# A change to a kernel

A Trainium2 kernel in raw Bass. Each change is traced through the code before it is run; then its result is given, and at the end why.

## The inputs

The reference program's inputs, by name, type and shape:

~~~text
x: float32 [8, 128, 256]
ctx_2048: float32 [8, 128, 256]
L0_attn_Wq: float32 [256, 256]
L0_attn_Wk: float32 [256, 256]
L0_attn_Wv: float32 [256, 256]
L0_attn_Wo: float32 [256, 256]
L0_xattn_ssm_kernel: float32 [16, 256]
L0_xattn_D: float32 [16]
L0_ffn_gate_W_packed: int32 [2048, 128]
L0_ffn_gate_scales: float32 [2048, 8]
L0_ffn_up_W_packed: int32 [2048, 128]
L0_ffn_up_scales: float32 [2048, 8]
L0_ffn_down_W_packed: int32 [256, 1024]
L0_ffn_down_scales: float32 [256, 64]
~~~

## The kernel

This version passes the check below. Parts that the changes do not touch are left out, as marked.

~~~python
from contextlib import ExitStack
import concourse.bass as bass
from concourse import mybir
F32, F16, BF16, I32 = mybir.dt.float32, mybir.dt.float16, mybir.dt.bfloat16, mybir.dt.int32
ACT = mybir.ActivationFunctionType
ALU = mybir.AluOpType
AX = mybir.AxisListType
P = 128
B = 8
D = 256
CHUNKS = D // P
H = 16
DH = D // H
HD = 8
# ... lines 15 to 19 left out
RW = 4
# ... lines 21 to 23 left out
NEG = -1.0e30
# ... lines 25 to 30 left out
def build(nc, x_d, ctx_d, wqkv_d, wo_d, ker_d, skip_d, gu_scale_d, down_scale_d, codes_d, out_d):
    scr = nc.dram_tensor("qk_scratch", (2, 2, H, 3, DH, HALF), F16, kind="Internal").ap()
    ctx = ExitStack()
    with ctx:
        def sb(name, shape, dt=F32):
            return ctx.enter_context(nc.sbuf_tensor(name, shape, dt))
        def sem(name):
            return ctx.enter_context(nc.semaphore(name))
        def view(ap, dims, offset=0):
            return bass.AP(ap.tensor, ap.offset + offset, [list(ap.ap[0])] + [list(d) for d in dims])
        X = sb("X", [P, B, D])
        XN = sb("XN", [P, B, D])
        xTh = sb("xTh", [P, CHUNKS, B * P], F16)
        xTl = sb("xTl", [P, CHUNKS, B * P], F16)
# ... lines 45 to 65 left out
        QK = sb("QK", [P, 2, H // 2, B * P], F16)
# ... lines 67 to 72 left out
        IR = 4
        ih = late[:, 5120:6144].bitcast(F16).rearrange("p (r t) -> p r t", r=IR)
        il = late[:, 6144:7168].bitcast(F16).rearrange("p (r t) -> p r t", r=IR)
        vaug = sb("vaug", [P, B, H, 32])
# ... lines 77 to 82 left out
        pvs = sb("pvs", [P, 2, 512])
        tail = sb("tail", [P, H, DH + 1])
        num = sb("num", [P, H, DH + 1])
        rec = sb("rec", [P, H])
        o_sb = sb("o_sb", [P, 2, D])
        oT = sb("oT", [P, 2, CHUNKS, P])
        qx = sb("qx", [P, 2, 2 * H, 12])
        R = sb("R", [P, 2, 2 * H, HD])
# ... lines 91 to 99 left out
        mp = sb("mp", [P, 2, 112], BF16)
        mT = sb("mT", [112, 2, P], BF16)
        em = sb("em", [P, 4, H])
        ident = sb("ident", [P, P])
        anti = sb("anti", [P, P])
        identb = sb("identb", [P, P], BF16)
# ... lines 106 to 111 stand in the diff
        skip = sb("skip", [P, H])
        bank = [ctx.enter_context(nc.psum_tensor(f"bank{i}", [P, 512], F32)) for i in range(8)]
        s_x = [sem(f"s_xin{pr}") for pr in range(4)]
        s_w = [sem(f"s_w{c}") for c in "qkvo"]
        s_skip = sem("s_skip")
# ... lines 117 to 119 left out
        s_const = sem("s_const")
        s_zero = sem("s_zero")
        s_st = [sem(f"s_st{n}") for n in range(3)]
        s_mv = [sem(f"s_mv{n}") for n in range(3)]
        s_rstd = [sem(f"s_rstd{n}") for n in range(3)]
        s_xn = [sem(f"s_xn{n}") for n in range(3)]
# ... lines 126 to 131 left out
        s_pack = [[sem(f"s_pack{g}{k}") for k in range(2)] for g in range(2)]
# ... lines 133 to 136 left out
        s_s, s_max = sem("s_s"), sem("s_max")
        s_mch = sem("s_mch")
        s_em = sem("s_em")
        s_mpt = sem("s_mpt")
        s_mt = sem("s_mt")
        s_stt = sem("s_stt")
        s_exp, s_pv = sem("s_exp"), sem("s_pv")
        s_pvs, s_tok, s_suf = sem("s_pvs"), sem("s_tok"), sem("s_suf")
        s_och = sem("s_och")
        s_ot, s_ott, s_proj, s_x1 = sem("s_ot"), sem("s_ott"), sem("s_proj"), sem("s_x1")
        s_qt, s_qx, s_z, s_r = sem("s_qt"), sem("s_qx"), sem("s_z"), sem("s_r")
        s_rt, s_x2 = sem("s_rt"), sem("s_x2")
        s_yt, s_yth, s_ytl = sem("s_yt"), sem("s_yth"), sem("s_ytl")
        s_code = [sem(f"s_code{r}") for r in range(2)]
        s_bits = sem("s_bits")
        s_w32, s_ffh, s_ffl = sem("s_w32"), sem("s_ffh"), sem("s_ffl")
        s_g, s_u, s_sq, s_poly, s_th = sem("s_g"), sem("s_u"), sem("s_sq"), sem("s_poly"), sem("s_th")
        s_gel, s_act, s_ih, s_il, s_down = sem("s_gel"), sem("s_act"), sem("s_ih"), sem("s_il"), sem("s_down")
        s_il_last = sem("s_il_last")
        s_fin, s_out = sem("s_fin"), sem("s_out")
# ... lines 157 to 171 stand in the diff
        last_of = {j: u for u, (j, _, _) in enumerate(ORDER)}
        def early_units(t):
            return [u for u, tick in enumerate(UNIT_TICKS) if tick == t]
        def early_decode(t, at):
            return [j for j in range(EARLY) if DECODE[j] + at == t]
        def late_decode(u, at):
# ... lines 178 to 188 stand in the diff
            return bank[2 + (2 * h + lc) % 4] if h < CONV_EARLY else bank[6 + lc]
        def head_group(g):
            return g % 2, [4 * (g // 2) + j for j in range(4)]
        @block.sync
        def _(sp):
# ... lines 194 to 208 left out
            for g in range(2):
                sp.dma_start(T[:, 8 * g:8 * g + 8, :],
                             bass.AP(ker_d.tensor, ker_d.offset + 1 + 8 * g * 384,
                                     [[1, P], [384, 8], [1, D]])).then_inc(s_toep[g], 16)
            sp.dma_start(wo[:, :, :], wo_d.rearrange("(c p) n -> p c n", p=P)).then_inc(s_w[3], 16)
            for g in range(2):
# ... lines 215 to 220 left out
                for k in range(2):
                    sp.wait_ge(s_scr[2 * g + k], 96 if k == 0 else 64)
                    for par in range(2):
                        for two in range(2):
                            first = 1 if k == 0 and two else 0
                            src = scr[g, k, par::2, first:first + 2].rearrange("h s d t -> (s d) h t")
                            rows = 64 * par + 32 * two
                            sp.dma_start(QK[rows:rows + 32, k, :, HALF * g:HALF * g + HALF],
                                         src).then_inc(s_pack[g][k], 16)
            def load_codes(j):
# ... lines 231 to 240 left out
                sp.dma_start(scales[:, r, 512:768], bass.AP(
                    down_scale_d.tensor, down_scale_d.offset + j * 8 * D,
                    [[D, 8], [0, 16], [1, D]])).then_inc(s_code[r], 16)
            for j in range(STEPS):
                load_codes(j)
            for b in range(0, B, 2):
                sp.wait_ge(s_fin, b + 2)
                sp.dma_start(out_d[b:b + 2].rearrange("b t d -> t b d"), XN[:, b:b + 2, :]).then_inc(s_out, 16)
            sp.wait_ge(s_out, 16 * B // 2)
        @block.gpsimd
        def _(pool):
            g_ = nc.gpsimd
            z = [0]
            def own(ins):
                z[0] += 1
                ins.then_inc(s_zero, 1)
                pool.wait_ge(s_zero, z[0])
            own(g_.memset(ident[:, :], 0.0))
            g_.affine_select(out=ident[:, :], in_=ident[:, :], compare_op=ALU.not_equal, fill=1.0, base=0,
                             pattern=[[-1, P]], channel_multiplier=1).then_inc(s_const, 1)
            own(g_.memset(anti[:, :], 0.0))
            g_.affine_select(out=anti[:, :], in_=anti[:, :], compare_op=ALU.not_equal, fill=1.0,
                             base=-(P - 1), pattern=[[1, P]], channel_multiplier=1).then_inc(s_const, 1)
            own(g_.memset(nhalf[:, :], -0.5))
            def rstds(ln, n0, n):
                own(g_.tensor_scalar(veps[:, n0:n0 + n], mv[:, n0:n0 + n, 1], EPS, None, ALU.add))
                if ln == 0:
                    g_.tensor_tensor(rstd[:, n0:n0 + n], veps[:, n0:n0 + n], nhalf[:, n0:n0 + n],
                                     ALU.pow).then_inc(s_rstd[ln], n)
                else:
                    own(g_.tensor_tensor(rstd[:, n0:n0 + n], veps[:, n0:n0 + n], nhalf[:, n0:n0 + n], ALU.pow))
                    g_.tensor_scalar(shift[:, n0:n0 + 1], mv[:, n0:n0 + 1, 0], rstd[:, n0:n0 + 1], -1.0,
                                     ALU.mult, ALU.mult).then_inc(s_rstd[ln], 1)
            for n0, n in ((0, 2), (2, 2), (4, 4)):
                pool.wait_ge(s_mv[0], n0 + n)
                rstds(0, n0, n)
                if n0 == 2:
                    g_.memset(vaug[:, :, :, DH:DH + 1], 1.0).then_inc(s_const, 1)
                    g_.memset(vaug[:, :, :, DH + 1:32], 0.0).then_inc(s_const, 1)
            for m, sign in ((maskb, 1), (mask_t, -1)):
# ... lines 281 to 286 stand in the diff
                             pattern=[[-1, P]], channel_multiplier=1).then_inc(s_const, 1)
            def products(h):
                m = 1
                if h >= KVR:
                    for lc in range(2):
                        pool.wait_ge(s_y[lc], h - KVR + 1)
                a = kx[:, m, :, h, :]
                g_.tensor_tensor(
                    view(KV[:, h % KVR, m, :], [[40, B], [8, NPAIR], [1, HD]]),
                    view(a, [[12 * H, B], [0, NPAIR], [1, HD]]),
                    view(a, [[12 * H, B], [1, NPAIR], [1, HD]]), ALU.mult).then_inc(s_kv[1], 1)
# ... lines 298 to 300 left out
            own(g_.memset(later[:, :], 1.0))
            g_.affine_select(out=later[:, :], in_=later[:, :], compare_op=ALU.is_gt, fill=0.0, base=0,
                             pattern=[[-1, P]], channel_multiplier=1).then_inc(s_const, 1)
            own(g_.memset(guard[:, :], 0.0))
            own(g_.affine_select(out=guard[:, :], in_=guard[:, :], compare_op=ALU.not_equal, fill=NEG,
                                 base=-(P - 1), pattern=[[0, 1]], channel_multiplier=1))
            own(g_.memset(sel_row[:, :], 0.0))
            for first in (0, 16, 32, 64, 80, 96):
                own(g_.affine_select(out=sel_row[:, :], in_=sel_row[:, :], compare_op=ALU.not_equal, fill=-1.0,
                                     base=-first, pattern=[[-1, H]], channel_multiplier=1))
            g_.memset(mp[:, 1, 48:64], 0.0).then_inc(s_const, 1)
            def split_max(b):
                r = b % 2
                pool.wait_ge(s_max, 4 * b + 4)
                if b >= 2:
                    pool.wait_ge(s_em, b - 1)
                g_.tensor_scalar(mm[:, r, :], mx[:, r, :], guard[:, 0:1], None, ALU.max).then_inc(s_mch, 1)
                pool.wait_ge(s_mch, 5 * b + 1)
                if b >= 2:
                    pool.wait_ge(s_mpt, b - 1)
# ... lines 321 to 332 left out
            def conv_products(b, lc):
# ... lines 334 to 341 left out
                g_.tensor_tensor(view(Z[:, r], [[16 * NSLOT, H], [8, NPAIR], [1, HD]], slots),
                                 view(early, [[80 * B, H], [8, NPAIR], [1, HD]], convolved),
                                 view(qx[:, r], [[24, H], [1, NPAIR], [1, HD]], q), ALU.mult).then_inc(s_z, 1)
                g_.tensor_tensor(view(Z[:, r], [[16 * NSLOT, H], [HD + 1, 3], [1, HD]], slots + 8 * NPAIR + 1),
                                 view(early, [[80 * B, H], [8, 3], [1, HD]], convolved + 8),
                                 view(qx[:, r], [[24, H], [0, 3], [1, HD]], q), ALU.mult).then_inc(s_z, 1)
            def decode_scale(j, nib):
# ... lines 349 to 355 left out
                g_.tensor_tensor(W32[:, nib, :], view(bits[:, :].bitcast(F16), [[2, 768]], nib),
                                 scales[:, j % 2, :], ALU.mult).then_inc(s_w32, 1)
            def act_lo(u):
# ... lines 359 to 361 left out
                g_.tensor_tensor(il[:, u % IR], act[:, u % 2], ih[:, u % IR], ALU.subtract).then_inc(s_il, 1)
            for h in range(KVR, CONV_EARLY + CONV_RATE):
                products(h)
            for t in range(TICKS):
                for h in conv_heads(t + 1):
                    if h >= KVR:
                        products(h)
                for b in batch(t, T_MIX):
                    conv_products(b, 0)
                for j in early_decode(t, 2):
                    decode_scale(j, 1)
                for b in batch(t, T_SPLIT):
                    split_max(b)
                if t == T_ZERO:
# ... lines 376 to 381 stand in the diff
                for u in early_units(t):
                    if u >= 1:
# ... lines 384 to 392 stand in the diff
                for nib in range(2):
                    for j in late_decode(u, 1 + nib):
                        decode_scale(j, nib)
                act_lo(u)
        @block.scalar
        def _(sc):
            s_ = nc.scalar
            def weight_hi(w):
                sc.wait_ge(s_w[w], 16)
                s_.activation(wqkvh[:, :, w, :], wqkv32[:, :, w, :], ACT.Copy).then_inc(s_wh, 1)
            def x_hi(g):
                for pr in range(2 * g, 2 * g + 2):
                    sc.wait_ge(s_xt, pr + 1)
                    s_.activation(xTh[:, :, 256 * pr:256 * pr + 256].rearrange("p c (b t) -> p b c t", b=2),
                                  bank[pr % 2][:, :].rearrange("p (b c t) -> p b c t", b=2, c=2),
                                  ACT.Copy).then_inc(s_xth, 1)
            def q_hi(g):
                for n in range(4):
                    sc.wait_ge(s_qk, 4 * g + n + 1)
                    s_.activation(nat[:, g, n // 2, n % 2, 0, :], bank[2 + n][:, :],
                                  ACT.Copy).then_inc(s_qkh, 1)
            def v_out(g):
                for b in range(4 * g, 4 * g + 4):
                    sc.wait_ge(s_v, b + 1)
                    s_.activation(vaug[:, b, :, 0:DH],
                                  bank[6 + b % 2][:, 0:D].rearrange("p (h d) -> p h d", h=H),
                                  ACT.Copy).then_inc(s_vs, 1)
# ... lines 420 to 428 left out
            sc.wait_ge(s_const, 8)
            s_.activation(sel[:, :, :], view(sel_row[:, :], [[1, H], [0, P]]), ACT.Copy).then_inc(s_sel, 1)
            def conv_out(h, lc):
                if h == STAGING_HEAD and lc == 0:
                    sc.wait_ge(s_wl, 3)
                    for g in range(2):
                        for k in range(2):
                            sc.wait_ge(s_scr[2 * g + k], 96 if k == 0 else 64)
                sc.wait_ge(s_y[lc], h + 1)
                s_.activation(Ys[:, h, lc],
                              conv_bank(h, lc)[:, 0:320].rearrange("p (b k) -> p b k", b=B),
                              ACT.Copy).then_inc(s_ys[lc], 1)
            def exp_max(b):
                sc.wait_ge(s_mch, 5 * b + 1)
                if b >= 4:
                    sc.wait_ge(s_och, 4 * (b - 4) + 1)
                s_.activation(em[:, b % 4, :], mm[:, b % 2, :], ACT.Exp, scale=-SCALE).then_inc(s_em, 1)
            def probs(b, g):
                n = 4 * b + g
                sc.wait_ge(s_stt, n + 1)
                if n >= PR:
                    sc.wait_ge(s_pv, n - PR + 1)
                s_.activation(PT[:, n % PR].rearrange("p a b -> p (a b)"), bank[2 + n % 2][:, :],
                              ACT.Exp, scale=SCALE).then_inc(s_exp, 1)
            def pv_out(b):
                sc.wait_ge(s_pv, 4 * b + 4)
                if b >= 2:
                    sc.wait_ge(s_tok, b - 1)
                s_.activation(pvs[:, b % 2, :], bank[4 + b % 2][:, :], ACT.Copy).then_inc(s_pvs, 1)
            def w_hi_step(j):
                sc.wait_ge(s_w32, 2 * (j + 1))
                if j == 2:
                    sc.wait_ge(s_suf, B)
                    sc.wait_ge(s_pv, 4 * B)
                if j >= RW:
                    sc.wait_ge(s_down, last_of[j - RW] + 1)
                s_.activation(Wh[j % RW], W32[:, :, :], ACT.Copy, scale=DECODE_GAIN).then_inc(s_ffh, 1)
            def act_hi(u):
                sc.wait_ge(s_act, u + 1)
                if u >= IR:
                    sc.wait_ge(s_down, u - IR + 1)
                s_.activation(ih[:, u % IR], act[:, u % 2], ACT.Copy).then_inc(s_ih, 1)
            def unit(u):
                sc.wait_ge(s_g, u + 1)
                if u >= 2:
                    sc.wait_ge(s_poly, u - 1)
                s_.activation(sq[:, u % 2], bank[2 * (u % 2)][:, :], ACT.Square).then_inc(s_sq, 1)
                if u >= 1:
                    act_hi(u - 1)
                sc.wait_ge(s_poly, u + 1)
                if u >= 2:
                    sc.wait_ge(s_gel, u - 1)
                s_.activation(th[:, u % 2], poly[:, u % 2], ACT.Tanh, scale=TANH_SCALE).then_inc(s_th, 1)
            def ln_apply(ln, b):
                sc.wait_ge(s_x1 if ln == 1 else s_x2, b + 1)
                sc.wait_ge(s_rstd[ln], b + 1)
                s_.activation(XN[:, b, :], X[:, b, :], ACT.Identity, bias=shift[:, b:b + 1],
                              scale=rstd[:, b:b + 1]).then_inc(s_xn[ln], 1)
            for h in range(CONV_EARLY):
# ... lines 488 to 512 stand in the diff
                    if b >= 2:
# ... lines 514 to 538 stand in the diff
                unit(u)
                for j in late_decode(u, 3):
                    w_hi_step(j)
            act_hi(UNITS - 1)
        @block.vector
        def _(ve):
            v_ = nc.vector
            def ln_stats(ln, b):
                v_.bn_stats(out=stats[:, b, :], in_=X[:, b, :]).then_inc(s_st[ln], 1)
                ve.wait_ge(s_st[ln], b + 1)
                v_.bn_aggr(out=mv[:, b, :], in_=stats[:, b, :]).then_inc(s_mv[ln], 1)
            def ln_apply(ln, b, n):
                ve.wait_ge(s_rstd[ln], n)
                v_.tensor_scalar(XN[:, b, :], X[:, b, :], mv[:, b, 0:1], rstd[:, b:b + 1],
                                 ALU.subtract, ALU.mult).then_inc(s_xn[ln], 1)
            def x_lo(pr):
                ve.wait_ge(s_xth, pr + 1)
                v_.tensor_tensor(xTl[:, :, 256 * pr:256 * pr + 256].rearrange("p c (b t) -> p b c t", b=2),
                                 bank[pr % 2][:, :].rearrange("p (b c t) -> p b c t", b=2, c=2),
                                 xTh[:, :, 256 * pr:256 * pr + 256].rearrange("p c (b t) -> p b c t", b=2),
                                 ALU.subtract).then_inc(s_xtl, 1)
            def weight_lo(w):
                ve.wait_ge(s_wh, w + 1)
                v_.tensor_tensor(wqkvl[:, :, w, :], wqkv32[:, :, w, :], wqkvh[:, :, w, :],
                                 ALU.subtract).then_inc(s_wl, 1)
            for b in range(4):
                if b % 2 == 0:
                    ve.wait_ge(s_x[b // 2], 16)
# ... lines 567 to 573 left out
            ve.wait_ge(s_x[2], 16)
# ... lines 575 to 646 left out
            def codes_join(j):
# ... lines 648 to 650 left out
                ve.wait_ge(s_bits, 4 * j + 3)
                v_.tensor_tensor(bits[:, :], bits[:, :], codes[:, r, :], ALU.bitwise_or).then_inc(s_bits, 1)
            def w_lo(j):
                ve.wait_ge(s_ffh, j + 1)
                v_.scalar_tensor_tensor(out=Wl[j % RW].rearrange("p a b -> p (a b)"),
                                        in0=W32[:, :, :].rearrange("p a b -> p (a b)"), scalar=DECODE_GAIN,
                                        in1=Wh[j % RW].rearrange("p a b -> p (a b)"),
                                        op0=ALU.mult, op1=ALU.subtract).then_inc(s_ffl, 1)
            def sum_slots(b, half):
                ve.wait_ge(s_z, 4 * b + 2 * half + 2)
                if half == 0 and b >= 2:
                    ve.wait_ge(s_rt, b - 1)
                v_.tensor_reduce(R[:, b % 2, H * half:H * half + H],
                                 view(Z[:, b % 2], [[16 * NSLOT, H], [1, HD], [8, NSLOT]], 8 * NSLOT * half),
                                 AX.X, ALU.add).then_inc(s_r, 1)
            def poly_step(u):
                ve.wait_ge(s_sq, u + 1)
                if u >= 2:
                    ve.wait_ge(s_th, u - 1)
                v_.scalar_tensor_tensor(out=poly[:, u % 2], in0=sq[:, u % 2], scalar=GATE_K,
                                        in1=bank[2 * (u % 2)][:, :], op0=ALU.add, op1=ALU.mult).then_inc(s_poly, 1)
            def gate_up(u):
                ve.wait_ge(s_th, u + 1)
                v_.scalar_tensor_tensor(out=gel[:, u % 2], in0=th[:, u % 2], scalar=1.0,
                                        in1=bank[2 * (u % 2)][:, :], op0=ALU.add, op1=ALU.mult).then_inc(s_gel, 1)
                ve.wait_ge(s_gel, u + 1)
                ve.wait_ge(s_u, u + 1)
                if u >= 2:
                    ve.wait_ge(s_il, u - 1)
                v_.scalar_tensor_tensor(out=act[:, u % 2], in0=bank[2 * (u % 2) + 1][:, :], scalar=UP_SCALE,
                                        in1=gel[:, u % 2], op0=ALU.mult, op1=ALU.mult).then_inc(s_act, 1)
            for t in range(TICKS):
                for h in conv_heads(t + 1):
                    if h >= KVR:
                        products(h)
                for b, g in group(t, T_SCORES):
                    group_max(b, g)
# ... lines 688 to 702 stand in the diff
                    ve.wait_ge(s_proj, b + 1)
# ... lines 704 to 709 stand in the diff
                for j in early_decode(t, 0):
                    codes_split(j)
                    codes_join(j)
                for j in early_decode(t, 3):
                    w_lo(j)
# ... lines 715 to 723 left out
            ve.wait_ge(s_ih, UNITS)
            v_.tensor_tensor(il[:, (UNITS - 1) % IR], act[:, (UNITS - 1) % 2], ih[:, (UNITS - 1) % IR],
                             ALU.subtract).then_inc(s_il_last, 1)
            for b in range(B):
                if b in (0, 4, 6):
                    ve.wait_ge(s_down, UNITS - 1 + b // 4 + b // 6)
                v_.scalar_tensor_tensor(out=XN[:, b, :], in0=bank[4 + b // 2][:, D * (b % 2):D * (b % 2) + D],
# ... lines 731 to 733 left out
        def _(pe):
            t_ = nc.tensor
            mmul = t_.matmul
            pe.wait_ge(s_const, 1)
            def transpose_x(g):
                for pr in range(2 * g, 2 * g + 2):
                    for b in (2 * pr, 2 * pr + 1):
                        pe.wait_ge(s_xn[0], b + 1)
                        if pr >= 2 and b % 2 == 0:
                            pe.wait_ge(s_xtl, pr - 1)
                        for c in range(2):
                            last = t_.transpose(bank[pr % 2][:, 256 * (b % 2) + P * c:256 * (b % 2) + P * c + P],
# ... lines 746 to 782 left out
            def take(n, last_reader, count):
                pe.wait_ge(*reader[n])
                reader[n] = (last_reader, count)
            def convolve(h, lc):
                if h >= CONV_EARLY:
                    take(6 + lc, s_ys[lc], h + 1)
# ... lines 789 to 791 left out
                if lc == 0:
                    pe.wait_ge(s_tdiag, h + 1)
                    pe.wait_ge(s_kv[0], h + 1)
                    mmul(out, T[:, h, 0:P], KV[:, h % KVR, 0, :], start=True, stop=True).then_inc(s_y[0], 1)
                else:
                    mmul(out, T[:, h, P:2 * P], KV[:, h % KVR, 0, :], start=True, stop=False)
                    pe.wait_ge(s_kv[1], h + 1)
                    mmul(out, T[:, h, 0:P], KV[:, h % KVR, 1, :], start=False, stop=True).then_inc(s_y[1], 1)
# ... lines 800 to 844 stand in the diff
                if g == 0:
                    if b == 0:
                        pe.wait_ge(s_vs, B)
                        pe.wait_ge(s_const, 8)
                    if b >= 2:
                        pe.wait_ge(s_och, 4 * (b - 2) + 2)
                for j in range(4):
                    last = mmul(bank[4 + b % 2][32 * j:32 * j + 32, P * g:P * g + P], vaug[:, b, 4 * g + j, :],
                                PT[:, n % PR, j, :], start=True, stop=True)
                last.then_inc(s_pv, 1)
            def gate_and_up(u):
                j, nib, g = ORDER[u]
                if u == 0:
                    pe.wait_ge(s_max, 4 * B)
                    pe.wait_ge(s_exp, 4 * B)
                if (j, nib) == (0, 0):
                    pe.wait_ge(s_ytl, 4 * g + 4)
                pe.wait_ge(s_ffl, j + 1)
                for w, (out, signal) in enumerate(((bank[2 * (u % 2)], s_g), (bank[2 * (u % 2) + 1], s_u))):
                    if u >= 2:
                        pe.wait_ge(s_gel if w == 0 else s_act, u - 1)
                    col = slice(256 * w + P * nib, 256 * w + P * nib + P)
                    three(out[:, :],
                          lambda c: Wh[j % RW][:, c, col], lambda c: Wl[j % RW][:, c, col],
                          lambda c: xTh[:, c, HALF * g:HALF * g + HALF],
                          lambda c: xTl[:, c, HALF * g:HALF * g + HALF], range(2)).then_inc(signal, 1)
            def down(u):
                j, nib, g = ORDER[u]
                if (j, nib) == (0, 0):
                    if g == 0:
                        pe.wait_ge(s_och, 4 * B)
                    else:
                        pe.wait_ge(s_x1, B)
                        pe.wait_ge(s_qx, 2 * B)
                        pe.wait_ge(s_ytl, B)
# ... lines 880 to 883 left out
                for tt in range(4):
                    b = 4 * g + tt
                    out = bank[4 + b // 2][:, D * (b % 2):D * (b % 2) + D]
                    t = slice(P * tt, P * tt + P)
                    for n, (a, w) in enumerate(((ih, Wh), (ih, Wl), (il, Wh))):
                        last = mmul(out, a[:, u % IR, t], w[j % RW][:, nib, 512:768],
                                    start=((j, nib) == (0, 0) and tt % 2 == 0 and n == 0),
                                    stop=((j, nib) == (STEPS - 1, 1) and n == 2),
                                    skip_group_check=True)
# ... lines 893 to 901 stand in the diff
                    pe.wait_ge(s_r, 2 * b + 2)
                    pe.wait_ge(s_x1, b + 1)
                    mmul(bank[6][:, 0:D], ident[:, :], X[:, b, :], start=True, stop=False, skip_group_check=True)
                    for c in range(2):
                        last = mmul(bank[6][:, P * c:P * c + P],
# ... lines 907 to 917 stand in the diff
                    for c in range(2):
# ... lines 919 to 939 stand in the diff
                    if b == 0:
                        pe.wait_ge(s_w[3], 16)
                    for c in range(2):
# ... lines 943 to 968 stand in the diff
            down(UNITS - 2)
            down(UNITS - 1)
def kernel(x, ctx_2048, L0_attn_Wq, L0_attn_Wk, L0_attn_Wv, L0_attn_Wo, L0_xattn_ssm_kernel, L0_xattn_D,
           L0_ffn_gate_W_packed, L0_ffn_gate_scales, L0_ffn_up_W_packed, L0_ffn_up_scales,
           L0_ffn_down_W_packed, L0_ffn_down_scales):
# ... lines 974 to 978 left out
    def regroup(a, axis):
        a = arr(a)
        a = np.moveaxis(a, axis, 0)
        a = a.reshape(2, 4, 2, DH, D).transpose(0, 2, 1, 3, 4).reshape(D, D)
        return np.moveaxis(a, 0, axis)
    keys = arr(ctx_2048).transpose(2, 0, 1).reshape(2, P, B, H, HD)[:, ::-1]
# ... lines 985 to 989 left out
    def by_step(rows):
        k = rows.shape[1]
        return rows.reshape(STEPS, P, 2, k).transpose(0, 3, 2, 1).reshape(STEPS, k, 2 * P)
# ... lines 993 to 1009 left out
~~~

## The check

Each version is built for the chip and then run in the instruction-level simulator with its race detector on. The run must end, and the outputs must be finite and agree with the reference within bounds. A version can fail by a data race, a semaphore race, a deadlock, NaN or inf, wrong values, a read of memory that it has not written, or a refusal by the build. The simulator fills memory that was never written with NaN and refuses most reads of bytes that still belong to an earlier tile. The race detector takes semaphore waits and drains, with what follows from them, as order. Queue order serves between TensorE's matmuls and transposes, except in the row-tile case below; on another engine it does not order a compute instruction's write after an earlier compute instruction's read, whatever the distance. It also counts as data races, when nothing orders them, two engines on one PSUM bank and 32-partition quadrant, reads included; two matmuls from different row tiles of one tiling mode into one bank and quadrant; and two Pool instructions in which different Q7 cores both read or both write the same 16 partitions, the cores being counted from each operand's start partition. A wait on an engine's compute instruction covers its earlier compute instructions. Most reads of SBUF or PSUM bytes last written under another tensor's name are refused, padding included.

## Change 1, to the kernel above

~~~diff
--- before.py
+++ after.py
@@ -106,6 +106,9 @@
         later = sb("later", [P, P])
         maskb = sb("maskb", [P, P], BF16)
         mask_t = sb("mask_t", [P, P], BF16)
+        swapb = sb("swapb", [P, P], BF16)
+        maskw = sb("maskw", [P, P], BF16)
+        maskw_t = sb("maskw_t", [P, P], BF16)
         sel = sb("sel", [112, H, P], BF16)
         sel_row = sb("sel_row", [112, H], BF16)
         guard = sb("guard", [P, 1])
@@ -157,15 +160,15 @@
         block = ctx.enter_context(nc.Block())
         (T_SCORES, T_SPLIT, T_MPT, T_ST, T_ATT, T_PVOUT, T_TOK, T_NORM, T_OT, T_PROJ, T_LN2, T_RSTD2, T_APPLY2,
          T_QT, T_MIX, T_MIX2, T_SUM, T_SUM2, T_RT, T_LN3, T_RSTD3, T_APPLY3, T_YT) = (
-            0, 4, 5, 6, 8, 11, 12, 12, 14, 15, 15, 16, 17, 20, 21, 21, 23, 24, 26, 26, 27, 28, 30)
+            0, 2, 3, 4, 5, 6, 7, 7, 8, 8, 8, 9, 9, 10, 11, 11, 12, 12, 13, 13, 14, 14, 15)
         CONV_EARLY = 6
-        CONV_RATE = 1
-        UNIT_TICKS = (43, 45, 48, 49, 51, 52, 57, 62)
+        CONV_RATE = 2
+        UNIT_TICKS = (22, 23, 24, 25, 26, 27, 28, 29)
         EARLY = len(UNIT_TICKS) // 2
-        T_ZERO = 14
-        DECODE = (14, 17, 37, 42)
+        T_ZERO = 7
+        DECODE = (7, 9, 19, 21)
         DECODE_AHEAD = 7
-        TICKS = max(4 * (B - 1) + T_YT, UNIT_TICKS[-1],
+        TICKS = max(2 * (B - 1) + T_YT, UNIT_TICKS[-1],
                     DECODE[EARLY - 1] + 3) + 1
         ORDER = ([(j, n, g) for g in range(2) for j in range(EARLY) for n in range(2)]
                  + [(j, n, g) for j in range(EARLY, STEPS) for n in range(2) for g in range(2)])
@@ -178,11 +181,13 @@
             j, rest = divmod(u - at + DECODE_AHEAD, 4)
             return [j] if rest == 0 and EARLY <= j < STEPS else []
         def batch(t, at):
-            b, r = divmod(t - at, 4)
+            b, r = divmod(t - at, 2)
             return [b] if r == 0 and 0 <= b < B else []
+        def pair_of_groups(t, at):
+            n = t - at
+            return [divmod(n, 2)] if 0 <= n < 2 * B else []
         def group(t, at):
-            n = t - at
-            return [divmod(n, 4)] if 0 <= n < 4 * B else []
+            return [(b, 2 * p + par) for b, p in pair_of_groups(t, at) for par in range(2)]
         def conv_heads(t):
             return [h for h in range(CONV_EARLY + CONV_RATE * t, CONV_EARLY + CONV_RATE * (t + 1)) if h < H]
         def conv_bank(h, lc):
@@ -281,6 +286,15 @@
                 own(g_.memset(m[:, :], 0.0))
                 own(g_.affine_select(out=m[:, :], in_=m[:, :], compare_op=ALU.is_ge, fill=NEG, base=0,
                                      pattern=[[-sign, P]], channel_multiplier=sign))
+            for m, sign in ((maskw, 1), (maskw_t, -1)):
+                own(g_.memset(m[:, :], 0.0))
+                for half, base in ((slice(0, 64), 64), (slice(64, P), 0)):
+                    own(g_.affine_select(out=m[half, :], in_=m[half, :], compare_op=ALU.is_ge, fill=NEG,
+                                         base=sign * base, pattern=[[-sign, P]], channel_multiplier=sign))
+            own(g_.memset(swapb[:, :], 0.0))
+            for base in (-64, 64):
+                own(g_.affine_select(out=swapb[:, :], in_=swapb[:, :], compare_op=ALU.not_equal, fill=1.0,
+                                     base=base, pattern=[[-1, P]], channel_multiplier=1))
             g_.memset(mp[:, 0, 48:64], 0.0).then_inc(s_const, 1)
             own(g_.memset(identb[:, :], 0.0))
             g_.affine_select(out=identb[:, :], in_=identb[:, :], compare_op=ALU.not_equal, fill=1.0, base=0,
@@ -376,6 +390,9 @@
                     for lc in range(2):
                         pool.wait_ge(s_y[lc], H)
                     own(g_.memset(Z, 0.0))
+                for b in batch(t, T_RSTD2):
+                    pool.wait_ge(s_mv[1], b + 1)
+                    rstds(1, b, 1)
                 for b in batch(t, T_RSTD3):
                     pool.wait_ge(s_mv[2], b + 1)
                     rstds(2, b, 1)
@@ -384,9 +401,6 @@
                         act_lo(u - 1)
                 for j in early_decode(t, 1):
                     decode_scale(j, 0)
-                for b in batch(t, T_RSTD2):
-                    pool.wait_ge(s_mv[1], b + 1)
-                    rstds(1, b, 1)
                 for b in batch(t, T_MIX2):
                     conv_products(b, 1)
             for u in range(2 * EARLY - 1, UNITS - 1):
@@ -488,25 +502,22 @@
                 for lc in range(2):
                     conv_out(h, lc)
             for t in range(TICKS):
+                for b, g in group(t, T_ST):
+                    probs(b, g)
+                for b in batch(t, T_PVOUT):
+                    pv_out(b)
+                for h in conv_heads(t):
+                    conv_out(h, 0)
+                    conv_out(h, 1)
                 for b in batch(t, T_LN3):
                     sc.wait_ge(s_rt, b + 1)
                     s_.activation(X[:, b, :], bank[6][:, 0:D], ACT.Copy).then_inc(s_x2, 1)
-                for b in batch(t, T_QT):
-                    sc.wait_ge(s_qt, b + 1)
+                for b in batch(t, T_OT):
+                    sc.wait_ge(s_ot, b + 1)
                     if b >= 2:
-                        sc.wait_ge(s_z, 4 * (b - 2) + 4)
-                    s_.activation(view(qx[:, b % 2], [[12, 2], [24, H], [1, 4]], 8),
-                                  view(bank[7][:, :], [[P, 2], [8, H], [1, 4]]),
-                                  ACT.Copy).then_inc(s_qx, 1)
-                    s_.activation(view(qx[:, b % 2], [[12, 2], [24, H], [1, HD]]),
-                                  view(bank[7][:, :], [[P, 2], [8, H], [1, HD]]),
-                                  ACT.Copy).then_inc(s_qx, 1)
-                for h in conv_heads(t):
-                    conv_out(h, 0)
-                for h in conv_heads(t):
-                    conv_out(h, 1)
-                for u in early_units(t):
-                    unit(u)
+                        sc.wait_ge(s_proj, b - 1)
+                    s_.activation(oT[:, b % 2], bank[7][:, 0:D].rearrange("p (c t) -> p c t", c=2),
+                                  ACT.Copy).then_inc(s_ott, 1)
                 for b in batch(t, T_MPT):
                     exp_max(b)
                     sc.wait_ge(s_mpt, b + 1)
@@ -514,25 +525,27 @@
                         sc.wait_ge(s_stt, 4 * (b - 2) + 4)
                     s_.activation(mT[:, b % 2, :], bank[7][:, 0:64].bitcast(BF16)[0:112, :],
                                   ACT.Copy).then_inc(s_mt, 1)
-                for b in batch(t, T_OT):
-                    sc.wait_ge(s_ot, b + 1)
+                for b in batch(t, T_QT):
+                    sc.wait_ge(s_qt, b + 1)
                     if b >= 2:
-                        sc.wait_ge(s_proj, b - 1)
-                    s_.activation(oT[:, b % 2], bank[7][:, 0:D].rearrange("p (c t) -> p c t", c=2),
-                                  ACT.Copy).then_inc(s_ott, 1)
+                        sc.wait_ge(s_z, 4 * (b - 2) + 4)
+                    s_.activation(view(qx[:, b % 2], [[12, 2], [24, H], [1, 4]], 8),
+                                  view(bank[6][:, :], [[P, 2], [8, H], [1, 4]]),
+                                  ACT.Copy).then_inc(s_qx, 1)
+                    s_.activation(view(qx[:, b % 2], [[12, 2], [24, H], [1, HD]]),
+                                  view(bank[6][:, :], [[P, 2], [8, H], [1, HD]]),
+                                  ACT.Copy).then_inc(s_qx, 1)
                 for b in batch(t, T_YT):
                     sc.wait_ge(s_yt, b + 1)
                     s_.activation(xTh[:, :, P * b:P * b + P],
-                                  bank[6][:, 0:D].rearrange("p (c t) -> p c t", c=2),
+                                  bank[7][:, 0:D].rearrange("p (c t) -> p c t", c=2),
                                   ACT.Copy).then_inc(s_yth, 1)
                 for b in batch(t, T_APPLY3):
                     ln_apply(2, b)
                 for b in batch(t, T_APPLY2):
                     ln_apply(1, b)
-                for b, g in group(t, T_ST):
-                    probs(b, g)
-                for b in batch(t, T_PVOUT):
-                    pv_out(b)
+                for u in early_units(t):
+                    unit(u)
                 for j in early_decode(t, 2):
                     w_hi_step(j)
             for u in range(2 * EARLY, UNITS):
@@ -688,15 +701,10 @@
                 for b in batch(t, T_LN3):
                     ve.wait_ge(s_x2, b + 1)
                     ln_stats(2, b)
-                for b in batch(t, T_YT):
-                    ve.wait_ge(s_yth, b + 1)
-                    v_.tensor_tensor(xTl[:, :, P * b:P * b + P],
-                                     bank[6][:, 0:D].rearrange("p (c t) -> p c t", c=2),
-                                     xTh[:, :, P * b:P * b + P], ALU.subtract).then_inc(s_ytl, 1)
+                for b in batch(t, T_SUM):
+                    sum_slots(b, 0)
                 for b in batch(t, T_SUM2):
                     sum_slots(b, 1)
-                for b in batch(t, T_SUM):
-                    sum_slots(b, 0)
                 for b in batch(t, T_NORM):
                     normalise(b)
                 for b in batch(t, T_LN2):
@@ -704,6 +712,11 @@
                     v_.tensor_tensor(X[:, b, :], X[:, b, :], bank[7][:, 0:D], ALU.add).then_inc(s_x1, 1)
                     ve.wait_ge(s_x1, b + 1)
                     ln_stats(1, b)
+                for b in batch(t, T_YT):
+                    ve.wait_ge(s_yth, b + 1)
+                    v_.tensor_tensor(xTl[:, :, P * b:P * b + P],
+                                     bank[7][:, 0:D].rearrange("p (c t) -> p c t", c=2),
+                                     xTh[:, :, P * b:P * b + P], ALU.subtract).then_inc(s_ytl, 1)
                 for u in early_units(t):
                     poly_step(u)
                     gate_up(u)
@@ -800,45 +813,56 @@
             for h in range(CONV_EARLY):
                 for lc in range(2):
                     convolve(h, lc)
-            def scores(b, g):
-                n = 4 * b + g
-                if n < 2:
+            def causal(banks, mask, swapped, full):
+                half = [slice(0, 64), slice(64, P)]
+                for k in (full, 1 - full):
+                    width = P if k == full else 64
+                    first = 64 if k == 1 and width == 64 else 0
+                    for par in range(2):
+                        rows = half[par]
+                        pick, m = (identb, mask) if par == k else (swapb, swapped)
+                        mmul(view(banks[par][:, :], [[P, 4], [1, width]], first), pick[rows, :],
+                             view(m[rows, first:first + width], [[0, 4], [1, width]]),
+                             start=(k == full), stop=False, skip_group_check=True)
+            def scores(b, p):
+                n = 4 * b + 2 * p
+                if n == 0:
                     pe.wait_ge(s_xtl, 4)
+                    pe.wait_ge(s_const, 6)
                 else:
-                    pe.wait_ge(s_max, n - 1)
-                if n == 0:
-                    pe.wait_ge(s_const, 6)
-                par, pairs = head_group(g)
-                out = bank[n % 2]
-                mmul(out[:, :], identb[:, :], view(maskb[:, :], [[0, 4], [1, P]]), start=True, stop=False,
-                     skip_group_check=True)
-                rows = slice(64 * par, 64 * par + 64)
-                for j, pair in enumerate(pairs):
-                    last = mmul(out[:, P * j:P * j + P], QK[rows, 0, pair, P * b:P * b + P],
-                                QK[rows, 1, pair, P * b:P * b + P], start=False, stop=(j == 3),
-                                skip_group_check=True)
-                last.then_inc(s_s, 1)
-            def scores_t(b, g):
-                n = 4 * b + g
+                    pe.wait_ge(s_max, n)
+                causal(bank[0:2], maskb, maskw, 0)
+                for j in range(4):
+                    for par in range(2):
+                        pair = 4 * p + j
+                        rows = slice(64 * par, 64 * par + 64)
+                        last = mmul(bank[par][:, P * j:P * j + P], QK[rows, 0, pair, P * b:P * b + P],
+                                    QK[rows, 1, pair, P * b:P * b + P], start=False, stop=(j == 3),
+                                    skip_group_check=True)
+                        if j == 3:
+                            last.then_inc(s_s, 1)
+            def scores_t(b, p):
+                n = 4 * b + 2 * p
                 if n == 0:
                     for lc in range(2):
                         pe.wait_ge(s_ys[lc], CONV_EARLY)
                     pe.wait_ge(s_sel, 1)
-                if n >= 2:
-                    pe.wait_ge(s_exp, n - 1)
-                par, pairs = head_group(g)
-                out = bank[2 + n % 2]
-                rows = slice(64 * par, 64 * par + 64)
-                mrows = slice(64 * par, 64 * par + 48)
-                mmul(out[:, :], identb[:, :], view(mask_t[:, :], [[0, 4], [1, P]]), start=True, stop=False,
-                     skip_group_check=True)
-                for j, pair in enumerate(pairs):
-                    o = out[:, P * j:P * j + P]
-                    mmul(o, sel[mrows, 4 * g + j, :], mT[mrows, b % 2, :], start=False, stop=False,
-                         skip_group_check=True)
-                    last = mmul(o, QK[rows, 1, pair, P * b:P * b + P], QK[rows, 0, pair, P * b:P * b + P],
-                                start=False, stop=(j == 3), skip_group_check=True)
-                last.then_inc(s_stt, 1)
+                else:
+                    pe.wait_ge(s_exp, n)
+                causal(bank[2:4], mask_t, maskw_t, 1)
+                for j in range(4):
+                    pair = 4 * p + j
+                    for par in range(2):
+                        mrows = slice(64 * par, 64 * par + 48)
+                        mmul(bank[2 + par][:, P * j:P * j + P], sel[mrows, 4 * (2 * p + par) + j, :],
+                             mT[mrows, b % 2, :], start=False, stop=False, skip_group_check=True)
+                    for par in range(2):
+                        rows = slice(64 * par, 64 * par + 64)
+                        last = mmul(bank[2 + par][:, P * j:P * j + P], QK[rows, 1, pair, P * b:P * b + P],
+                                    QK[rows, 0, pair, P * b:P * b + P], start=False, stop=(j == 3),
+                                    skip_group_check=True)
+                        if j == 3:
+                            last.then_inc(s_stt, 1)
             def attend(b, g):
                 n = 4 * b + g
                 pe.wait_ge(s_exp, n + 1)
@@ -893,9 +917,19 @@
                     if tt == 3 or tt == 1 and u == UNITS - 1:
                         last.then_inc(s_down, 1)
             for t in range(TICKS):
+                for b, p in pair_of_groups(t, T_SCORES):
+                    if p == 0 and b % 4 == 0:
+                        for k in range(2):
+                            pe.wait_ge(s_pack[b // 4][k], 64)
+                    scores(b, p)
+                for b, p in pair_of_groups(t, T_ST):
+                    if p == 0:
+                        pe.wait_ge(s_mt, b + 1)
+                    scores_t(b, p)
+                for b, g in group(t, T_ATT):
+                    attend(b, g)
                 for h in conv_heads(t):
                     convolve(h, 0)
-                for h in conv_heads(t):
                     convolve(h, 1)
                 for b in batch(t, T_RT):
                     take(6, s_x2, b + 1)
@@ -907,11 +941,6 @@
                                     R[:, b % 2, H * c:H * c + H, :].rearrange("p h i -> p (h i)"),
                                     ident[:, :], start=False, stop=(c == 1), skip_group_check=True)
                     last.then_inc(s_rt, 1)
-                for b, g in group(t, T_SCORES):
-                    if g == 0 and b % 4 == 0:
-                        for k in range(2):
-                            pe.wait_ge(s_pack[b // 4][k], 64)
-                    scores(b, g)
                 for b in batch(t, T_OT):
                     take(7, s_ott, b + 1)
                     pe.wait_ge(s_och, 4 * b + 4)
@@ -919,21 +948,26 @@
                         last = t_.transpose(bank[7][:, P * c:P * c + P], o_sb[:, b % 2, P * c:P * c + P],
                                             ident[:, :])
                     last.then_inc(s_ot, 1)
-                for b, g in group(t, T_ST):
-                    if g == 0:
-                        pe.wait_ge(s_mt, b + 1)
-                    scores_t(b, g)
                 for b in batch(t, T_MPT):
                     take(7, s_mt, b + 1)
                     pe.wait_ge(s_mch, 5 * b + 5)
                     t_.transpose(bank[7][:, 0:64].bitcast(BF16)[0:112, :], mp[:, b % 2, :],
                                  identb[:, :]).then_inc(s_mpt, 1)
                 for b in batch(t, T_QT):
-                    take(7, s_qx, 2 * b + 2)
+                    take(6, s_qx, 2 * b + 2)
                     pe.wait_ge(s_xn[1], b + 1)
                     for c in range(2):
-                        last = t_.transpose(bank[7][:, P * c:P * c + P], XN[:, b, P * c:P * c + P], ident[:, :])
+                        last = t_.transpose(bank[6][:, P * c:P * c + P], XN[:, b, P * c:P * c + P], ident[:, :])
                     last.then_inc(s_qt, 1)
+                for b in batch(t, T_TOK):
+                    pe.wait_ge(s_pvs, b + 1)
+                    for g in range(4):
+                        last = t_.transpose(bank[4 + b % 2][:, P * g:P * g + P], pvs[:, b % 2, P * g:P * g + P],
+                                            ident[:, :])
+                    last.then_inc(s_tok, 1)
+                    take(6, s_och, 4 * b + 1)
+                    mmul(bank[6][:, 0:272], later[:, :], vaug[:, b, :, 0:DH + 1],
+                         start=True, stop=True).then_inc(s_suf, 1)
                 for b in batch(t, T_PROJ):
                     take(7, s_x1, b + 1)
                     pe.wait_ge(s_ott, b + 1)
@@ -943,26 +977,15 @@
                         last = mmul(bank[7][:, 0:D], oT[:, b % 2, c, :], wo[:, c, :], start=(c == 0), stop=(c == 1))
                     last.then_inc(s_proj, 1)
                 for b in batch(t, T_YT):
-                    take(6, s_ytl, b + 1)
+                    take(7, s_ytl, b + 1)
                     pe.wait_ge(s_xn[2], b + 1)
                     for c in range(2):
-                        last = t_.transpose(bank[6][:, P * c:P * c + P], XN[:, b, c::2], ident[:, :])
+                        last = t_.transpose(bank[7][:, P * c:P * c + P], XN[:, b, c::2], ident[:, :])
                     last.then_inc(s_yt, 1)
-                for b in batch(t, T_TOK):
-                    pe.wait_ge(s_pvs, b + 1)
-                    for g in range(4):
-                        last = t_.transpose(bank[4 + b % 2][:, P * g:P * g + P], pvs[:, b % 2, P * g:P * g + P],
-                                            ident[:, :])
-                    last.then_inc(s_tok, 1)
-                    take(6, s_och, 4 * b + 1)
-                    mmul(bank[6][:, 0:272], later[:, :], vaug[:, b, :, 0:DH + 1],
-                         start=True, stop=True).then_inc(s_suf, 1)
                 for u in early_units(t):
                     gate_and_up(u)
                     if u >= 2:
                         down(u - 2)
-                for b, g in group(t, T_ATT):
-                    attend(b, g)
             for u in range(2 * EARLY, UNITS):
                 gate_and_up(u)
                 down(u - 2)
~~~

### Trace

1. The diff, hunk by hunk.
- SBUF: new `swapb`, `maskw`, `maskw_t`, each `[P, P]` BF16, 768 bytes per partition together.
- Timetable: batch period 4 to 2, `CONV_RATE` 1 to 2, new `T_*`, `UNIT_TICKS`, `T_ZERO`, `DECODE`.
- Helpers: `batch` divides by 2; `pair_of_groups` is new; `group` yields two groups a tick.
- Pool: builds the three constants; the `T_RSTD2` loop moves up.
- ACT: stages reordered; q is read from bank 6, y from bank 7.
- DVE: sums reordered; the y residue comes later, from bank 7.
- PE: `causal`, paired `scores` and `scores_t` on banks 0-3; stages reordered; QT takes bank 6, YT bank 7.

2. Are the constants written before PE reads them? Every new memset and `affine_select` is inside `own`, which waits on `s_zero`. Increments of `s_const` run ident 1, anti 2, vaug 3 and 4, `mp` row 0 5, `identb` 6. The `identb` increment comes after the new `own` calls, so `pe.wait_ge(s_const, 6)` covers all three tensors. The `slice(64, P)` selects start at 64, so their Q7 cores differ from those of the memset; the wait in `own` separates them. Closed.

3. Are the mask values right? `maskb` keeps p - t >= 0. With partitions counted from the operand's start, `maskw[64:128]` with base 0 holds rows 0..63 of that mask and `maskw[0:64]` with base 64 holds rows 64..127. For `maskw_t`, base -64 on the low half gives t - (q + 64) >= 0, row q + 64 of `mask_t`. `swapb` has ones at |p - t| = 64, from bases -64 and 64. The count from the operand's start is not printed as a rule for `affine_select`; the Trainium skill does not say. That remains a small doubt.

4. `causal(bank[0:2], maskb, maskw, 0)`: k = 0 has width 128 and `first` 0; k = 1 has width 64 and `first` 64. Output rows 64..127 are masked only at t > p >= 64, so width 64 suffices. For `full` = 1, k = 1 has full width and k = 0 has width 64 at 0, right for t < p < 64. For par = 1, k = 0, `swapb[64:128]` sends rows 64..127 of `maskw` to outputs 0..63. Other output rows get 0 times a finite NEG, which is 0. The first matmul per bank has `start=True` and covers 128 partitions by 512 columns; the rest accumulate. The values hold.

5. Do two row tiles meet in one bank? In `causal`, rows `half[par]` write `banks[par]`. In `scores`, rows 64*par write `bank[par]`. In `scores_t`, both `mrows` and `rows` of par write `bank[2 + par]`. Each bank has one row tile for the whole group. Mask, selector and product matmuls of one bank therefore also keep queue order. Closed.

6. Reuse: `scores` waits `s_max` >= 4b+2p, all earlier maxima, before writing either bank; for b = 3, p = 1 that is 14. `scores_t` waits `s_exp` >= 4b+2p likewise. The increments at j = 3 go par 0, then par 1, matching n and n + 1 and bank 2 + n % 2 in `probs`. Could par 1's increment meet the wait meant for par 0? The Trainium skill's TensorE page reports that matmuls of different tiles complete in program order, and the check says that a wait on an engine's compute instruction covers its earlier compute instructions. A detector stricter across row tiles would be the danger; the printed rules do not show that for semaphores.

7. Timetable, tick 0: PE waits `s_pack[0]`, does scores(0,0), then heads 6 and 7. DVE and Pool form products 8 and 9 first; these wait only on convolutions, and PE's tick 0 needs no maximum. Rate 2 finishes heads 14 and 15 at tick 4. Does scores_t(0,0) at tick 4 overwrite live convolution banks? It waits `s_ys` at 6 for both lc, so banks 2-5 are clear. T_ZERO at 7 waits `s_y` = H. No cycle.

8. Even tick 10: PE does scores(5,0), scores_t(3,0), attend(2,2), attend(2,3), OT(1), QT(0), PROJ(1). scores(5,0) needs `s_max` 20, from ticks 8 and 9. scores_t(3,0) needs `s_mt` 4, ACT tick 9, after split_max(3) in Pool tick 8. QT(0) takes bank 6 after `s_och` 5, normalise(1), tick 9; its `s_xn[1]` comes from APPLY2(0), ACT tick 9, after RSTD2(0), Pool tick 9, after LN2(0), DVE tick 8. PROJ waits `s_ott` 2, which ACT gives without needing PROJ(1). Closed.

9. Odd tick 21: PE does RT(4), TOK(7), YT(3). RT(4) waits `s_r` 10 from tick 20; ACT copies bank 6 and raises `s_x2`; TOK's `take(6, ...)` waits for that; normalise(7) follows. YT(3) uses bank 7, whose last reader is `s_x1` of PROJ(6), or the MPT copy in ticks that have one; ACT serves MPT before YT. w_hi_step(2), last on ACT, needs `s_suf` 8 and `s_pv` 32; TOK(7) does not need it. Closed.

10. Bank 6 order: convolve lc 0, then QT on even ticks, RT and suffix on odd ones, each through `take`. Bank 7: convolve lc 1, OT, PROJ, MPT, YT, each through `take`. DVE's second y read follows `s_yth`, and `take` records `s_ytl`. At the end `down` for g = 1 waits `s_x1`, `s_qx` and `s_ytl` at their totals. Bank 6's last reader is now RT(7)'s copy, `s_x2` 8: is that wait missing? PE's YT(7) waited `s_xn[2]` 8, and ln_apply(2,7) waited `s_x2` 8, so it follows.

11. Decode: W32 of step 0 is written at ticks 8 and 9, `w_hi` at 9, `w_lo` at 10; decode_scale(1,0) is last on Pool in tick 10, and DVE's tick 10 needs nothing after it. Step 3: codes 21, scale 22 and 23, `w_lo` 24; unit 6 is at 28. Unit 0 at tick 22 needs `s_ytl` 4, YT(3) at 21. down(0) at tick 24 needs `s_och` 32, tick 21, and act_lo(0), tick 23. TICKS = max(29, 29, 24) + 1 = 30, so YT(7) at 29 runs. EARLY stays 4 and the late decode is unchanged.

12. Rings: Z and qx repeat every two batches; conv_products(b) at 2b+11 comes after sums of b-2 at 2b+8, and ACT's `qx` write waits `s_z`. `em` repeats every four: 2b+11 against normalise at 2b+7, with the `s_och` wait. XN and X rewrites follow the chain `s_qt`, `s_qx`, `s_z`, `s_r`, `s_rt`, `s_x2`. Does moving RSTD2 disturb anything? It still waits `s_mv[1]`. The waits of `normalise`, `codes_split` and the start of `conv_products`, and the aliases of the late buffers, are left out, as is a full space total.

13. No printed fault is found. The riskiest new access is the pair of row tiles running together; it is closed by `banks[par]` with `rows = half[par]`, and reuse by `pe.wait_ge(s_max, n)` and `pe.wait_ge(s_exp, n)`. Remaining doubts are the partition base in `affine_select`, increments across row tiles and omitted alias waits. The forecast is a pass.

Verdict before the run: it passes the check (chance of passing: 75 in 100).

### Result

The version passed the check. It also gave the right result on a Trainium2 chip.

## Why change 1 passed

A near version failed with a data race:

~~~text
PsumBankConflict: PSUM bank conflict (core 0): PE WRITE(bank1) and the earlier PE WRITE(bank1) both use PSUM bank 1, partitions 0-31, and nothing orders them: the earlier instruction is PE instruction #132 and engine PE is only synchronized with PE instructions through #124. PSUM collision: two Tensor Engine matmuls from different row tiles (stationary operands at SBUF partitions 64 and 0, tiling mode 64x128) write the same PSUM bank quadrant (partitions 0-127 and 0-127) without ordering. The PE array runs different row tiles of one tiling mode concurrently; on trn2 this is NRT error 1004 (PSUM_COLLISION) at 4 or more fp32 columns per matmul and silently wrong sums at 1-2 columns.
[cut]
~~~

From that version to this one (the hunks that bear on the fault; 9 others are left out):

~~~diff
--- before.py
+++ after.py
@@ -107,4 +107,7 @@
         maskb = sb("maskb", [P, P], BF16)
         mask_t = sb("mask_t", [P, P], BF16)
+        swapb = sb("swapb", [P, P], BF16)
+        maskw = sb("maskw", [P, P], BF16)
+        maskw_t = sb("maskw_t", [P, P], BF16)
         sel = sb("sel", [112, H, P], BF16)
         sel_row = sb("sel_row", [112, H], BF16)
@@ -284,4 +287,13 @@
                 own(g_.affine_select(out=m[:, :], in_=m[:, :], compare_op=ALU.is_ge, fill=NEG, base=0,
                                      pattern=[[-sign, P]], channel_multiplier=sign))
+            for m, sign in ((maskw, 1), (maskw_t, -1)):
+                own(g_.memset(m[:, :], 0.0))
+                for half, base in ((slice(0, 64), 64), (slice(64, P), 0)):
+                    own(g_.affine_select(out=m[half, :], in_=m[half, :], compare_op=ALU.is_ge, fill=NEG,
+                                         base=sign * base, pattern=[[-sign, P]], channel_multiplier=sign))
+            own(g_.memset(swapb[:, :], 0.0))
+            for base in (-64, 64):
+                own(g_.affine_select(out=swapb[:, :], in_=swapb[:, :], compare_op=ALU.not_equal, fill=1.0,
+                                     base=base, pattern=[[-1, P]], channel_multiplier=1))
             g_.memset(mp[:, 0, 48:64], 0.0).then_inc(s_const, 1)
             own(g_.memset(identb[:, :], 0.0))
@@ -802,12 +814,15 @@
                 for lc in range(2):
                     convolve(h, lc)
-            def causal(banks, mask, full):
-                half = [slice(0, 64), slice(64, 128)]
-                for par, k in ((full, full), (1 - full, 1 - full), (1 - full, full), (full, 1 - full)):
+            def causal(banks, mask, swapped, full):
+                half = [slice(0, 64), slice(64, P)]
+                for k in (full, 1 - full):
                     width = P if k == full else 64
                     first = 64 if k == 1 and width == 64 else 0
-                    mmul(view(banks[par][:, :], [[P, 4], [1, width]], first), identb[half[k], :],
-                         view(mask[half[k], first:first + width], [[0, 4], [1, width]]),
-                         start=(par == k), stop=False, skip_group_check=True)
+                    for par in range(2):
+                        rows = half[par]
+                        pick, m = (identb, mask) if par == k else (swapb, swapped)
+                        mmul(view(banks[par][:, :], [[P, 4], [1, width]], first), pick[rows, :],
+                             view(m[rows, first:first + width], [[0, 4], [1, width]]),
+                             start=(k == full), stop=False, skip_group_check=True)
             def scores(b, p):
                 n = 4 * b + 2 * p
@@ -817,5 +832,5 @@
                 else:
                     pe.wait_ge(s_max, n)
-                causal(bank[0:2], maskb, 0)
+                causal(bank[0:2], maskb, maskw, 0)
                 for j in range(4):
                     for par in range(2):
@@ -835,5 +850,5 @@
                 else:
                     pe.wait_ge(s_exp, n)
-                causal(bank[2:4], mask_t, 1)
+                causal(bank[2:4], mask_t, maskw_t, 1)
                 for j in range(4):
                     pair = 4 * p + j
~~~

The easiest place to break is `causal`. Each bank needs mask rows from both halves, and the two 64-row halves of the array are separate row tiles. The rule comes from the check and the message, and the Trainium skill's PSUM page agrees: different row tiles of one tiling mode must not write one bank and quadrant at the same time, and queue order does not help across them.

The near version walked `(full, full), (1 - full, 1 - full), (1 - full, full), (full, 1 - full)` with `identb[half[k], :]`. With `full` 0, bank 1 received k = 1 from partitions 64 up, then k = 0 from partitions 0 up. The message reports bank 1, with stationary operands at 64 and 0. It does not name source lines, so these two matmuls are the likely pair.

This version sets `rows = half[par]` and writes `banks[par]`, so a bank's mask matmuls all come from one row tile. Where `par != k`, `swapb` and `maskw` or `maskw_t` hold the other half's mask on the partitions of the bank's own row tile, so the values stay right. The products use `64 * par` and the selectors start there too. Bank reuse is held by `pe.wait_ge(s_max, n)` and `pe.wait_ge(s_exp, n)`.

The trace in hindsight. The forecast was right. Step 5 decided it: `half[par]` goes with `banks[par]`, and scores, selectors and products follow the same parity; step 4 showed that the masks still add up. 

The result settles three doubts left open. The half-tile `affine_select` bases of step 3 give right values in the simulator and on the chip. The increments from two row tiles in step 6 raise no semaphore race in the check. The space total left open in step 12 fits.

Steps 11 and 12 touch left-out lines: the waits of `decode_scale`, `normalise`, `codes_split` and the start of `conv_products`. Step 11's claim that DVE's tick 10 "needs nothing after it" leans partly on such lines.

To carry over. When a change interleaves matmuls on different row tiles, list for every PSUM bank the start partition of each matmul's stationary operand, mask and helper matmuls included.
